# A change to a kernel

A Trainium2 kernel in raw Bass. Each change is traced through the code before it is run; then its result is given, and at the end why.

## The inputs

From the reference program:

~~~python
kernel_name = 'mk_cond_seq_d2_seqx_r8_a44a9b'
~~~

The reference program's inputs, by name, type and shape:

~~~text
x: float32 [16, 128, 128]
cond_1024: float32 [16, 128]
mask_BxS_bk1: bool [16, 128]
L0_cond_norm1_w: float32 [128]
L0_cond_film1_w: float32 [128, 256]
L0_cond_film1_b: float32 [256]
L0_cond_q_w: float32 [128, 128]
L0_cond_q_b: float32 [128]
L0_cond_k_w: float32 [128, 128]
L0_cond_k_b: float32 [128]
L0_cond_v_w: float32 [128, 128]
L0_cond_v_b: float32 [128]
L0_cond_proj_w: float32 [128, 128]
L0_cond_proj_b: float32 [128]
L0_cond_norm2_w: float32 [128]
L0_cond_film2_w: float32 [128, 256]
L0_cond_film2_b: float32 [256]
L0_cond_mlp_w1: float32 [128, 512]
L0_cond_mlp_b1: float32 [512]
L0_cond_mlp_w2: float32 [512, 128]
L0_cond_mlp_b2: float32 [128]
L1_cond_qkv_w: float32 [384, 128]
L1_cond_qkv_b: float32 [384]
L1_cond_proj_w: float32 [128, 128]
L1_cond_proj_b: float32 [128]
L1_cond_fc1_w: float32 [512, 128]
L1_cond_fc1_b: float32 [512]
L1_cond_fc2_w: float32 [128, 512]
L1_cond_fc2_b: float32 [128]
L1_cond_ada_w: float32 [768, 128]
L1_cond_ada_b: float32 [768]
~~~

## The kernel

This version passes the check below.

~~~python
from contextlib import ExitStack
import concourse.bass as bass
from concourse import mybir
F32 = mybir.dt.float32
F32R = mybir.dt.float32r
BF16 = mybir.dt.bfloat16
I32 = mybir.dt.int32
ALU = mybir.AluOpType
ACT = mybir.ActivationFunctionType
AX = mybir.AxisListType
B, N, C = 16, 128, 128
H, HD = 16, 8
F = 4 * C
FC = F // C
G = 4
EPS = 1e-6
MASKED = -1e9
MASK_ROW, MAX_ROW = HD, HD + 1
TILE = 32
LEAD = 7
_W = [("cond", B), ("film1", 2 * C), ("film2", 2 * C), ("cols0", 16), ("q", C), ("k", C), ("vt", C),
      ("proj", C), ("x_end", 0), ("mlp1", F), ("mlp2", F), ("m_end", 0), ("ada", 6 * C),
      ("cols1", 16), ("q1", C), ("k1", C), ("v1", C), ("proj1", C), ("fc1", F), ("fc2", F)]
W_AT, _n = {}, 0
for _name, _size in _W:
    W_AT[_name] = _n
    _n += _size
W_ALL = _n
_R = [("proj_b", C), ("mlp_b2", C), ("proj1_b", C), ("fc2_b", C), ("gate_b", 2 * C)]
R_AT, _n = {}, 0
for _name, _size in _R:
    R_AT[_name] = _n
    _n += _size
R_ALL = _n
def build(nc, x, weights, rows, mask, gates, out):
    with ExitStack() as ctx:
        def sb(name, shape, dt=F32):
            return ctx.enter_context(nc.sbuf_tensor(name, shape, dt))
        def sem(name):
            return ctx.enter_context(nc.semaphore(name))
        W = sb("W", [128, W_ALL])
        R = sb("R", [128, R_ALL])
        xs = sb("xs", [N, B, C])
        xb = sb("xb", [N, B, C])
        agg = sb("agg", [N, G, 2])
        mean = sb("mean", [N, 2, B])
        rstd = sb("rstd", [N, 4, B])
        var_eps = sb("var_eps", [N, 4, B])
        mean_sq = sb("mean_sq", [N, G])
        bn = sb("bn", [N, G, 6])
        bn_c = sb("bn_c", [N, 6])
        agg_c = sb("agg_c", [N, 2])
        half = sb("half", [N, B])
        ident = sb("ident", [128, 128])
        xn = [sb(f"xn{u}", [N, G, C]) for u in range(2)]
        hT = [sb(f"hT{u}", [C, G, N]) for u in range(2)]
        scale = sb("scale", [C, 4, B])
        shift = sb("shift", [C, 4, B])
        shared = sb("shared", [128, 8, G, N])
        qT, kT, v0, p0 = ([shared[:, 2 * n + u] for u in range(2)] for n in range(4))
        pT0 = [sb(f"apT{u}", [N, G, N]) for u in range(2)]
        amax = sb("amax", [N, 2, G])
        aden = sb("aden", [N, 2, G])
        arden = sb("arden", [N, 2, G])
        wvp = sb("wvp", [C, C])
        bias_a = sb("bias_a", [N, C])
        bcol = sb("bcol", [C, N])
        hid = [sb(f"hid{u}", [128, FC, G, N]) for u in range(2)]
        gmul = [sb(f"gmul{u}", [N, G, C]) for u in range(2)]
        cond_e = sb("cond_e", [C, B])
        cond_s = sb("cond_s", [C, B])
        cond_r = sb("cond_r", [C, B])
        silu = sb("silu", [C, B])
        gate_rows = sb("gate_rows", [B, 2, C])
        gate = sb("gate", [N, B, 2, C])
        pbias1 = sb("pbias1", [N, C])
        bcol1 = sb("bcol1", [C, N])
        gtmp = sb("gtmp", [N, G, C])
        mask_i = gate[:, 0:B // 2].rearrange("n b g c -> n (b g c)").bitcast(I32)
        mask_b = sb("mask_b", [128, B, N], BF16)
        mask_ri = sb("mask_ri", [B, N], I32)
        aug = sb("aug", [B, 3, N])
        aug_rows = nc.dram_tensor("aug_rows", (3, B, N), F32, kind="Internal").ap()
        spare = sb("spare", [N, 1])
        xc = [sb(f"xc{u}", [N, C]) for u in range(4)]
        hc = [sb(f"hc{u}", [C, G, N]) for u in range(2)]
        q_sb, k_sb = pT0
        q_pad = sb("q_pad", [128, 4, B, N])
        k_pad = sb("k_pad", [128, 4, B, N])
        vx = [sb(f"vx{u}", [N, G, 8 * 64]) for u in range(2)]
        nm = [sb(f"nm{u}", [N, 16]) for u in range(2)]
        nmT = [sb(f"nmT{u}", [16, N]) for u in range(2)]
        pT = [shared[:, 4 * u:4 * u + 4] for u in range(2)]
        oT = [sb(f"oT{u}", [128, 2, N]) for u in range(2)]
        rden = [sb(f"rden{u}", [N, 16]) for u in range(2)]
        on = [sb(f"on{u}", [N, 16, HD]) for u in range(2)]
        onT = [sb(f"onT{u}", [C, N]) for u in range(2)]
        attn = [sb(f"attn{u}", [N, C]) for u in range(2)]
        gated = [sb(f"gated{u}", [N, C]) for u in range(2)]
        ps = ctx.enter_context(nc.psum_tensor("ps", [128, 8, 512], F32))
        def bank(i):
            return ps[:, i, :].rearrange("p (g n) -> p g n", g=G)
        def w(name, size=C, at=0):
            a = W_AT[name] + at
            return W[:, a:a + size]
        def row(name, size=C, at=0):
            a = R_AT[name] + at
            return R[:, a:a + size]
        def col(name, j):
            return w(name, 1, j)
        COL = {"q_b": 0, "k_b": 1, "v_b": 2, "n1": 3, "n2": 4, "film1": 5, "film2": 7, "mlp_b1": 9}
        COL1 = {"ada": 0, "v_b": 6, "fc1": 7, "q_b": 11, "k_b": 12}
        names = """x_in0 x_in1 x_in2 x_in3 w_film w_attn0 w_ada w_mlp0 w_block1 rows_in mask_in mask_rin gate_out gate_in y_out
            ident_ok half_ok spare_ok stats_ok film_mm film_one film_ok silu_e silu_one silu_ok
            ada_mm ada_ok gate_ok  wvp_mm wvp_ok bias_ok bcol_ok pbias_ok pad_zero aug_ok aug_out aug_in maskb_ok c_vinit
            a_pow a_xn a_xb a_T a_h a_Q a_K a_V a_qT a_kT a_v a_S a_max a_exp a_PT a_pT a_PV a_rden a_res
            b_pow b_xn b_xb b_T b_h b_M1 b_gelu b_M2 b_res
            c_pow c_xb c_gp c_xc c_Tx c_h c_Q c_K c_V c_q c_k c_v c_qs c_ks
            c_S c_max c_NT c_nm c_nms0 c_nms1 c_T c_exp c_PV c_oT c_T2 c_rden c_on c_T3 c_onT c_pr c_at c_ga c_res c_st
            d_pow d_xn d_xb d_T d_h d_M1 d_gelu d_M2 d_gm d_gp d_res""".split()
        s = {n: sem(n) for n in names}
        PER_GROUP = 2 * G + 2
        def stats_end(k, g):
            return PER_GROUP * (G * k + g + 1)
        UP = (2, 3, 0, 1)
        K_BANK = (7, 6, 6, 6)
        V_BANK = (4, 6, 6, 6)
        block = ctx.enter_context(nc.Block())
        @block.sync
        def _(sp):
            sp.dma_start(xs[:, 0:G], x[:, 0:G]).then_inc(s["x_in0"], 16)
            for n, (a, b) in enumerate((("q", "x_end"), ("ada", "q1"), ("mlp1", "m_end"), ("q1", None))):
                a, b = W_AT[a], W_AT[b] if b else W_ALL
                sp.dma_start(W[:, a:b], weights[:, a:b]).then_inc(s[("w_attn0", "w_ada", "w_mlp0", "w_block1")[n]], 16)
                if n == 0:
                    for g in range(1, 4):
                        sp.dma_start(xs[:, G * g:G * g + G], x[:, G * g:G * g + G]).then_inc(s[f"x_in{g}"], 16)
            sp.wait_ge(s["pad_zero"], 2)
            sp.wait_ge(s["aug_ok"], 3)
            sp.dma_start(aug_rows.rearrange("k b n -> b k n"), aug[:]).then_inc(s["aug_out"], 16)
            sp.wait_ge(s["aug_out"], 16)
            for k, (to, at) in enumerate(((q_pad, MASK_ROW), (k_pad, MASK_ROW), (k_pad, MAX_ROW))):
                sp.dma_start(to[at:128:TILE].rearrange("r t b n -> r t (b n)"),
                             aug_rows[k].rearrange("b n -> (b n)").partition_broadcast(4).unsqueeze(1)
                             .broadcast_to((4, 4, B * N))).then_inc(s["aug_in"], 16)
            sp.wait_ge(s["gate_ok"], 1)
            sp.dma_start(gates, gate_rows[:].rearrange("b g c -> b (g c)")).then_inc(s["gate_out"], 16)
            sp.wait_ge(s["gate_out"], 16)
            sp.wait_ge(s["maskb_ok"], 1)
            sp.dma_start(gate[:], gates.rearrange("b f -> (b f)").partition_broadcast(128)).then_inc(s["gate_in"], 16)
            def spread(to, of, g, signal):
                for r in range(4):
                    sp.dma_start(to[TILE * r:TILE * r + HD, :, G * g:G * g + G], of[TILE * r:TILE * r + TILE])\
                        .then_inc(s[signal], 16)
            def spread_q(g):
                sp.wait_ge(s["c_q"], g + 1)
                spread(q_pad, q_sb, g, "c_qs")
            def spread_k(g):
                sp.wait_ge(s["c_k"], g + 1)
                spread(k_pad, k_sb, g, "c_ks")
            def shift(b):
                sp.wait_ge(s["c_nm"], b + 1)
                sp.dma_start(q_pad[MAX_ROW:128:TILE, :, b], nmT[b % 2][:]).then_inc(s["c_nms" + "01"[b % 2]], 16)
            spread_q(0)
            spread_k(0)
            for b in range(B):
                shift(b)
                if b + G < B and b % G == 0:
                    spread_q(b // G + 1)
                if b + G < B and b % G == 1:
                    spread_k(b // G + 1)
            for n, (b, size) in enumerate(((0, G), (G, G), (2 * G, G), (3 * G, 2), (3 * G + 2, 2))):
                sp.wait_ge(s["d_res"], n + 1)
                sp.dma_start(out[:, b:b + size], xs[:, b:b + size]).then_inc(s["y_out"], 16)
            sp.wait_ge(s["y_out"], 5 * 16)
        @block.tensor
        def _(pe):
            mm = nc.tensor.matmul
            def transposes(dst, src, signal):
                for j in range(G):
                    ins = nc.tensor.transpose(dst[:, j], src[:, j], ident[:])
                ins.then_inc(signal, 1)
            def a_norm(g):
                pe.wait_ge(s["a_xn"], g + 1)
                transposes(bank(0), xn[g % 2], s["a_T"])
            def a_qk(g, n):
                if n == 0:
                    pe.wait_ge(s["a_h"], g + 1)
                mm(ps[:, 1 + n, :], w("qk"[n]), hT[g % 2][:], start=True, stop=True).then_inc(s[("a_Q", "a_K")[n]], 1)
            def a_value(g):
                pe.wait_ge(s["wvp_ok"], 1)
                for j in range(G):
                    ins = mm(bank(3)[:, j], hT[g % 2][:, j], wvp[:], start=True, stop=True, skip_group_check=True)
                ins.then_inc(s["a_V"], 1)
            def a_scores(g):
                u = g % 2
                pe.wait_ge(s["a_qT"], g + 1)
                pe.wait_ge(s["a_kT"], g + 1)
                for j in range(G):
                    ins = mm(bank(4 + 3 * u)[:, j], qT[u][:, j], kT[u][:, j], start=True, stop=True, skip_group_check=True)
                ins.then_inc(s["a_S"], 1)
                pe.wait_ge(s["a_v"], g + 1)
            def a_turn(g):
                pe.wait_ge(s["a_exp"], G * (g + 1))
                transposes(bank(5), p0[g % 2], s["a_PT"])
            def a_weighted(g):
                pe.wait_ge(s["a_pT"], g + 1)
                if g:
                    pe.wait_ge(s["a_res"], G * g)
                for j in range(G):
                    ins = mm(bank(6)[:, j], pT0[g % 2][:, j], v0[g % 2][:, j], start=True, stop=True, skip_group_check=True)
                ins.then_inc(s["a_PV"], 1)
            def m_norm(p, g, t_bank):
                pe.wait_ge(s[p + "xn"], g + 1)
                if g:
                    pe.wait_ge(s[p + "h"], g)
                transposes(bank(t_bank), xn[g % 2], s[p + "T"])
            def m_up(p, g, w1, h_bank, chunks=range(FC), some=slice(None)):
                for f in chunks[some]:
                    if f == chunks[0]:
                        pe.wait_ge(s[p + "h"], g + 1)
                    if g:
                        pe.wait_ge(s[p + "gelu"], FC * (g - 1) + chunks.index(f) + 1)
                    mm(ps[:, h_bank + f, :], w(w1, C, C * f), hT[g % 2][:], start=True, stop=True).then_inc(s[p + "M1"], 1)
            def m_down(p, g, w2, o_bank, js=range(G)):
                pe.wait_ge(s[p + "gelu"], FC * (g + 1))
                if p == "b_" and g:
                    pe.wait_ge(s["b_res"], g)
                if p == "d_" and g > 1:
                    pe.wait_ge(s["d_gm"], g - 1)
                for j in js:
                    for f in range(FC):
                        ins = mm(bank(o_bank)[:, j], hid[g % 2][:, f, j], w(w2, C, C * f),
                                 start=(f == 0), stop=(f == FC - 1), skip_group_check=True)
                    if j == G - 1 or (p == "d_" and j == G // 2 - 1):
                        ins.then_inc(s[p + "M2"], 1)
            def turn_x(b):
                pe.wait_ge(s["c_xc"], b + 1)
                nc.tensor.transpose(ps[:, 6, N * (b % G):N * (b % G) + N], xc[b % 4][:], ident[:]).then_inc(s["c_Tx"], 1)
            def project_q(g):
                pe.wait_ge(s["c_h"], G * (g + 1))
                mm(ps[:, 6, :], w("q1"), hc[g % 2][:], start=True, stop=True).then_inc(s["c_Q"], 1)
            def project_k(g):
                mm(ps[:, K_BANK[g], :], w("k1"), hc[g % 2][:], start=True, stop=True).then_inc(s["c_K"], 1)
            def project_v(g):
                for j in range(G):
                    ins = mm(bank(V_BANK[g])[:, j], hc[g % 2][:, j], w("v1"), start=True, stop=True,
                             skip_group_check=True)
                ins.then_inc(s["c_V"], 1)
            def scores(b):
                if b % G == 0:
                    pe.wait_ge(s["c_qs"], 64 * (b // G + 1))
                    pe.wait_ge(s["c_ks"], 64 * (b // G + 1))
                if b:
                    pe.wait_ge(s["c_max"], 2 * b)
                if b > 1:
                    pe.wait_ge(s["c_exp"], 2 * (b - 2) + 1)
                for t in range(4):
                    for r in range(4):
                        some = slice(TILE * r, TILE * r + TILE)
                        ins = mm(bank(r)[:, t], q_pad[some, t, b], k_pad[some, t, b], start=True, stop=True,
                                 skip_group_check=True)
                ins.then_inc(s["c_S"], 1)
            def scores_t(b):
                pe.wait_ge(s["c_nms" + "01"[b % 2]], 16 * (b // 2 + 1))
                if b + 1 < B:
                    pe.wait_ge(s["c_max"], 2 * (b + 1) + 1)
                else:
                    pe.wait_ge(s["c_exp"], 2 * (b - 1) + 1)
                if b == 0:
                    pe.wait_ge(s["b_res"], 4)
                    pe.wait_ge(s["c_v"], 1)
                else:
                    pe.wait_ge(s["c_oT"], b)
                if b > 1:
                    pe.wait_ge(s["c_onT"], b - 1)
                for t in range(4):
                    for r in range(4):
                        some = slice(TILE * r, TILE * r + TILE)
                        ins = mm(bank((0, 1, 4, 5)[r])[:, t], k_pad[some, t, b], q_pad[some, t, b], start=True, stop=True,
                                 skip_group_check=True)
                ins.then_inc(s["c_T"], 1)
            def turn_maxima(b):
                pe.wait_ge(s["c_max"], 2 * b + 2)
                nc.tensor.transpose(ps[0:16, 7, 3 * N:4 * N], nm[b % 2][:], ident[:]).then_inc(s["c_NT"], 1)
            def weighted(b):
                pe.wait_ge(s["c_exp"], 2 * b + 2)
                pe.wait_ge(s["c_v"], b // G + 1)
                v = vx[b // G % 2][:, b % G].rearrange("n (e j s c) -> n e j s c", e=2, j=4, s=2)
                p = pT[b % 2].rearrange("n (e s) j q -> n e j s q", e=2)
                for e in range(2):
                    for s2 in range(2):
                        for j in range(4):
                            ins = mm(ps[32 * j:32 * j + 32, 5, N * e:N * e + N], v[:, e, j, s2], p[:, e, j, s2],
                                     start=(s2 == 0), stop=(s2 == 1), skip_group_check=True)
                ins.then_inc(s["c_PV"], 1)
            def back_a(b):
                pe.wait_ge(s["c_oT"], b + 1)
                if b:
                    pe.wait_ge(s["c_at"], b)
                for e in range(2):
                    ins = nc.tensor.transpose(ps[:, 7, 128 * e:128 * e + 128], oT[b % 2][:, e], ident[:])
                ins.then_inc(s["c_T2"], 1)
            def back_b(b):
                pe.wait_ge(s["c_on"], b + 1)
                pe.wait_ge(s["c_exp"], min(2 * (b + 1) + 2, 2 * B))
                nc.tensor.transpose(ps[:, 4, 0:N], on[b % 2][:].rearrange("n h d -> n (h d)"), ident[:]).then_inc(s["c_T3"], 1)
            def back_c(b):
                pe.wait_ge(s["c_onT"], b + 1)
                pe.wait_ge(s["c_nm"], min(b + 3, B))
                pe.wait_ge(s["c_on"], min(b + 1, B))
                mm(ps[:, 7, 3 * N:3 * N + C], onT[b % 2][:], w("proj1"), start=True, stop=True).then_inc(s["c_pr"], 1)
            def step(b):
                if b < B:
                    scores(b)
                if 0 <= b - 3 < B:
                    back_b(b - 3)
                if 0 <= b - 2 < B:
                    weighted(b - 2)
                if b and b + LEAD < B:
                    if b % G == 1:
                        pe.wait_ge(s["c_q"], b // G + 2)
                    elif b % G == 2:
                        pe.wait_ge(s["c_k"], b // G + 2)
                    elif b % G == 3:
                        pe.wait_ge(s["c_v"], b // G + 2)
                    turn_x(b + LEAD)
                if 0 <= b - 3 < B:
                    back_c(b - 3)
                if b == B:
                    m_up("d_", 0, "fc1", 0, UP, slice(0, 2))
                if 0 <= b - 1 < B:
                    scores_t(b - 1)
                if 0 <= b - 2 < B:
                    back_a(b - 2)
                if b < B:
                    turn_maxima(b)
                if b % G < 3 and b // G + 1 < B // G:
                    g = b // G + 1
                    pe.wait_ge(s["c_h"], min(b + LEAD + 1, B))
                    if b % G == 0:
                        project_q(g)
                    elif b % G == 1:
                        pe.wait_ge(s["c_q"], g + 1)
                        project_k(g)
                    else:
                        pe.wait_ge(s["c_k"], g + 1)
                        project_v(g)
            pe.wait_ge(s["w_film"], 16)
            for j in range(4):
                ins = mm(ps[:, 7, B * j:B * j + B], w(("film1", "film2")[j // 2], C, C * (j % 2)), w("cond", B),
                         start=(j == 0), stop=True, skip_group_check=True)
            ins.then_inc(s["film_mm"], 1)
            pe.wait_ge(s["ident_ok"], 2)
            a_norm(0)
            pe.wait_ge(s["w_attn0"], 16)
            mm(ps[:, 6, 0:C], w("vt"), w("proj"), start=True, stop=True).then_inc(s["wvp_mm"], 1)
            pe.wait_ge(s["bcol_ok"], 1)
            mm(ps[:, 5, 0:C], bcol[:], w("proj"), start=True, stop=True).then_inc(s["wvp_mm"], 1)
            a_qk(0, 0)
            a_norm(1)
            a_qk(0, 1)
            a_value(0)
            a_scores(0)
            for g in range(3):
                a_qk(g + 1, 0)
                a_qk(g + 1, 1)
                a_value(g + 1)
                if g < 2:
                    a_norm(g + 2)
                if g == 0:
                    pe.wait_ge(s["bias_ok"], 1)
                a_turn(g)
                if g == 2:
                    m_norm("b_", 0, 4)
                a_scores(g + 1)
                a_weighted(g)
            pe.wait_ge(s["w_mlp0"], 16)
            m_up("b_", 0, "mlp1", 0)
            a_turn(3)
            m_norm("b_", 1, 4)
            a_weighted(3)
            pe.wait_ge(s["w_ada"], 16)
            pe.wait_ge(s["silu_ok"], 1)
            for n, j in enumerate((1, 4, 0, 3)):
                ins = mm(ps[:, 7, B * n:B * n + B], w("ada", C, C * j), silu[:], start=(n == 0), stop=True,
                         skip_group_check=True)
            for n, j in enumerate((2, 5)):
                mm(ps[0:B, 7, C * n + C:C * n + 2 * C], silu[:], w("ada", C, C * j), start=False, stop=True,
                   skip_group_check=True)
            pe.wait_ge(s["w_block1"], 16)
            pe.wait_ge(s["bcol_ok"], 2)
            mm(ps[:, 7, 3 * C:4 * C], bcol1[:], w("proj1"), start=False, stop=True, skip_group_check=True)\
                .then_inc(s["ada_mm"], 1)
            m_down("b_", 0, "mlp2", 5)
            m_up("b_", 1, "mlp1", 0)
            m_norm("b_", 2, 4)
            m_up("b_", 2, "mlp1", 0)
            m_norm("b_", 3, 4)
            pe.wait_ge(s["a_res"], B)
            for b in range(G):
                turn_x(b)
            m_down("b_", 1, "mlp2", 5)
            project_q(0)
            pe.wait_ge(s["pbias_ok"], 1)
            project_k(0)
            m_up("b_", 3, "mlp1", 0)
            project_v(0)
            m_down("b_", 2, "mlp2", 5)
            pe.wait_ge(s["c_q"], 1)
            for b in range(G, 2 * G):
                turn_x(b)
            m_down("b_", 3, "mlp2", 5)
            pe.wait_ge(s["c_vinit"], 4)
            pe.wait_ge(s["aug_in"], 3 * 16)
            pe.wait_ge(s["b_gelu"], FC * 4)
            for b in range(B):
                step(b)
            pe.wait_ge(s["c_v"], B // G)
            m_norm("d_", 0, 6)
            pe.wait_ge(s["c_max"], 2 * B)
            step(B)
            m_norm("d_", 1, 6)
            pe.wait_ge(s["c_exp"], 2 * B - 1)
            m_up("d_", 0, "fc1", 0, UP, slice(2, 4))
            step(B + 1)
            m_up("d_", 1, "fc1", 0, UP, slice(0, 2))
            step(B + 2)
            m_up("d_", 1, "fc1", 0, UP, slice(2, 4))
            m_norm("d_", 2, 6)
            pe.wait_ge(s["c_at"], B)
            m_down("d_", 0, "fc2", 7)
            m_up("d_", 2, "fc1", 0, UP)
            m_norm("d_", 3, 6)
            m_down("d_", 1, "fc2", 5)
            m_up("d_", 3, "fc1", 0, UP)
            m_down("d_", 2, "fc2", 7)
            m_down("d_", 3, "fc2", 5, range(2))
            m_down("d_", 3, "fc2", 6, range(2, 4))
        @block.scalar
        def _(act):
            a = nc.scalar.activation
            act.dma_start(W[:, 0:W_AT["q"]], weights[:, 0:W_AT["q"]]).then_inc(s["w_film"], 16)
            act.dma_start(R[:, :], rows.partition_broadcast(128)).then_inc(s["rows_in"], 16)
            act.dma_start(mask_i, mask.rearrange("b n -> (b n)").partition_broadcast(128)).then_inc(s["mask_in"], 16)
            act.dma_start(mask_ri[:], mask).then_inc(s["mask_rin"], 16)
            act.wait_ge(s["w_film"], 16)
            a(cond_e[:], w("cond", B), ACT.Exp, scale=-1.0).then_inc(s["silu_e"], 1)
            def affine(p, g, k, src):
                act.wait_ge(s[p + "T"], g + 1)
                for j in range(G):
                    b = G * g + j
                    ins = a(hT[g % 2][:, j], src[:, j], ACT.Identity, bias=shift[:, k, b:b + 1],
                            scale=scale[:, k, b:b + 1])
                ins.then_inc(s[p + "h"], 1)
            def a_kv(g):
                act.wait_ge(s["a_K"], g + 1)
                a(kT[g % 2][:], bank(2), ACT.Identity, bias=col("cols0", COL["k_b"])).then_inc(s["a_kT"], 1)
                act.wait_ge(s["a_V"], g + 1)
                a(v0[g % 2][:], bank(3), ACT.Copy).then_inc(s["a_v"], 1)
            def a_exp(g):
                u = g % 2
                act.wait_ge(s["a_max"], g + 1)
                for j in range(G):
                    a(p0[u][:, j], bank(4 + 3 * u)[:, j], ACT.Exp, bias=amax[:, u, j:j + 1],
                      accum_out=aden[:, u, j:j + 1]).then_inc(s["a_exp"], 1)
            act.wait_ge(s["film_ok"], 2)
            affine("a_", 0, 0, bank(0))
            act.wait_ge(s["wvp_mm"], 1)
            a(wvp[:], ps[:, 6, 0:C], ACT.Copy).then_inc(s["wvp_ok"], 1)
            affine("a_", 1, 0, bank(0))
            a_kv(0)
            a_exp(0)
            for g in range(1, 4):
                a_kv(g)
                if g < 3:
                    affine("a_", g + 1, 0, bank(0))
                else:
                    affine("b_", 0, 1, bank(4))
                a_exp(g)
            def gelus(p, g, func, bcols, bat, h_bank, chunks=range(FC), some=slice(None)):
                for f in chunks[some]:
                    act.wait_ge(s[p + "M1"], FC * g + chunks.index(f) + 1)
                    if g > 1:
                        act.wait_ge(s[p + "M2"], (g - 1) * (2 if p == "d_" else 1))
                    a(hid[g % 2][:, f], bank(h_bank + f), func, bias=col(bcols, bat + f)).then_inc(s[p + "gelu"], 1)
            gelus("b_", 0, ACT.Gelu, "cols0", COL["mlp_b1"], 0)
            affine("b_", 1, 1, bank(4))
            gelus("b_", 1, ACT.Gelu, "cols0", COL["mlp_b1"], 0)
            affine("b_", 2, 1, bank(4))
            gelus("b_", 2, ACT.Gelu, "cols0", COL["mlp_b1"], 0)
            affine("b_", 3, 1, bank(4))
            def front_h(b):
                act.wait_ge(s["c_Tx"], {0: G, G: LEAD + 1}.get(b, b + 1))
                act.wait_ge(s["ada_ok"], 1)
                a(hc[b // G % 2][:, b % G], bank(6)[:, b % G], ACT.Identity, bias=shift[:, 2, b:b + 1],
                  scale=scale[:, 2, b:b + 1]).then_inc(s["c_h"], 1)
            def front_k(g):
                act.wait_ge(s["c_K"], g + 1)
                if g:
                    act.wait_ge(s["c_ks"], 64 * g)
                a(k_sb[:], bank(K_BANK[g]), ACT.Identity, bias=col("cols1", COL1["k_b"])).then_inc(s["c_k"], 1)
            def front_v(g):
                act.wait_ge(s["c_V"], g + 1)
                v = ps[:, V_BANK[g], :].rearrange("n (a k d) -> n a k d", k=2, d=HD)
                slots = vx[g % 2][:].rearrange("n b (a z) -> n (b a) z", z=64)
                for k in range(2):
                    ins = a(slots[:, :, 48 * k:48 * k + HD], v[:, :, k], ACT.Copy)
                ins.then_inc(s["c_v"], 1)
            def weights_of(b, e):
                act.wait_ge(s["c_T"], b + 1)
                a(pT[b % 2][:, 2 * e:2 * e + 2], ps[:, 4 * e:4 * e + 2, :].rearrange("n r (t q) -> n r t q", t=4),
                  ACT.Exp, scale=HD ** -0.5).then_inc(s["c_exp"], 1)
            def turned_o(b):
                act.wait_ge(s["c_T3"], b + 1)
                a(onT[b % 2][:], ps[:, 4, 0:N], ACT.Copy).then_inc(s["c_onT"], 1)
            def back_o(b):
                act.wait_ge(s["c_PV"], b + 1)
                a(oT[b % 2][:], ps[:, 5, 0:2 * N].rearrange("p (e n) -> p e n", e=2), ACT.Copy).then_inc(s["c_oT"], 1)
            def projected(b):
                act.wait_ge(s["c_pr"], b + 1)
                if b > 1:
                    act.wait_ge(s["c_ga"], b - 1)
                a(attn[b % 2][:], ps[:, 7, 3 * N:3 * N + C], ACT.Copy).then_inc(s["c_at"], 1)
            def step(b):
                if 0 <= b - 2 < B - 1:
                    weights_of(b - 2, 1)
                if b % G == 2 and b // G + 1 < B // G:
                    front_k(b // G + 1)
                elif b % G == 3 and b // G + 1 < B // G:
                    front_v(b // G + 1)
                if 0 <= b - 3 < B:
                    turned_o(b - 3)
                if 0 <= b - 2 < B:
                    back_o(b - 2)
                if b and b + LEAD < B:
                    front_h(b + LEAD)
                if 0 <= b - 3 < B:
                    projected(b - 3)
                if 0 <= b - 1 < B:
                    weights_of(b - 1, 0)
            gelu = ACT.Gelu_apprx_tanh
            def d_gelus(g, some=slice(None)):
                gelus("d_", g, gelu, "cols1", COL1["fc1"], 0, UP, some)
            for b in range(G):
                front_h(b)
            front_k(0)
            gelus("b_", 3, ACT.Gelu, "cols0", COL["mlp_b1"], 0)
            act.wait_ge(s["c_vinit"], 2)
            front_v(0)
            for b in range(G, 2 * G):
                front_h(b)
            act.wait_ge(s["spare_ok"], 1)
            a(spare[:], spare[:], ACT.Exp)
            for b in range(B):
                step(b)
            affine("d_", 0, 3, bank(6))
            step(B)
            weights_of(B - 1, 1)
            affine("d_", 1, 3, bank(6))
            d_gelus(0, slice(0, 1))
            step(B + 1)
            d_gelus(0, slice(1, 2))
            step(B + 2)
            d_gelus(0, slice(2, 4))
            d_gelus(1)
            affine("d_", 2, 3, bank(6))
            d_gelus(2)
            affine("d_", 3, 3, bank(6))
            d_gelus(3)
        @block.vector
        def _(dve):
            v = nc.vector
            v.memset(half[:], -0.5).then_inc(s["half_ok"], 1)
            v.memset(spare[:], 0.0).then_inc(s["spare_ok"], 1)
            v.memset(q_pad[:].rearrange("p t b n -> p (t b n)"), 0.0).then_inc(s["pad_zero"], 1)
            def statistics(k, g):
                ok = s["stats_ok"]
                base = stats_end(k, g) - PER_GROUP
                if base:
                    dve.wait_ge(ok, base)
                for j in range(G):
                    v.bn_stats(bn[:, j], xs[:, G * g + j]).then_inc(ok, 1)
                for j in range(G):
                    dve.wait_ge(ok, base + j + 1)
                    v.bn_aggr(agg[:, j], bn[:, j]).then_inc(ok, 1)
                ve = var_eps[:, k, G * g:G * g + G]
                dve.wait_ge(ok, base + 2 * G)
                if k < 2:
                    v.tensor_tensor(mean_sq[:], agg[:, :, 0], agg[:, :, 0], ALU.mult).then_inc(ok, 1)
                    dve.wait_ge(ok, base + 2 * G + 1)
                    v.scalar_tensor_tensor(out=ve, in0=agg[:, :, 1], scalar=EPS, in1=mean_sq[:], op0=ALU.add, op1=ALU.add)\
                        .then_inc(ok, 1)
                else:
                    v.tensor_copy(mean[:, 0, G * g:G * g + G], agg[:, :, 0]).then_inc(ok, 1)
                    v.tensor_scalar(ve, agg[:, :, 1], EPS, None, ALU.add).then_inc(ok, 1)
            def d_norm(g):
                dve.wait_ge(s["d_pow"], g + 1)
                if g > 1:
                    dve.wait_ge(s["d_T"], g - 1)
                for j in range(G):
                    b = G * g + j
                    ins = v.tensor_scalar(xn[g % 2][:, j], xs[:, b], mean[:, 1, b:b + 1], rstd[:, 3, b:b + 1],
                                          ALU.subtract, ALU.mult)
                ins.then_inc(s["d_xn"], 1)
            dve.wait_ge(s["x_in0"], 16)
            statistics(0, 0)
            dve.wait_ge(s["film_mm"], 1)
            for k, c in enumerate(("film1", "film2")):
                v.tensor_scalar(scale[:, k, :], ps[:, 7, 2 * B * k:2 * B * k + B], col("cols0", COL[c]), 1.0,
                                ALU.add, ALU.add).then_inc(s["film_one"], 1)
                v.tensor_scalar(shift[:, k, :], ps[:, 7, 2 * B * k + B:2 * B * k + 2 * B],
                                col("cols0", COL[c] + 1), None, ALU.add).then_inc(s["film_one"], 1)
            dve.wait_ge(s["film_one"], 4)
            for k, n in enumerate(("n1", "n2")):
                v.tensor_scalar(scale[:, k, :], scale[:, k, :], col("cols0", COL[n]), None, ALU.mult)\
                    .then_inc(s["film_ok"], 1)
            dve.wait_ge(s["x_in1"], 16)
            statistics(0, 1)
            dve.wait_ge(s["wvp_mm"], 2)
            dve.wait_ge(s["rows_in"], 16)
            v.tensor_tensor(bias_a[:], ps[:, 5, 0:C], row("proj_b"), ALU.add).then_inc(s["bias_ok"], 1)
            dve.wait_ge(s["x_in2"], 16)
            statistics(0, 2)
            def a_q(g):
                dve.wait_ge(s["a_Q"], g + 1)
                v.tensor_scalar(qT[g % 2][:], bank(1), col("cols0", COL["q_b"]), C ** -0.5, ALU.add, ALU.mult)\
                    .then_inc(s["a_qT"], 1)
            def a_max(g):
                u = g % 2
                dve.wait_ge(s["a_S"], g + 1)
                v.tensor_reduce(amax[:, u, :], bank(4 + 3 * u), AX.X, ALU.max, negate=True).then_inc(s["a_max"], 1)
            def a_turn(g):
                dve.wait_ge(s["a_PT"], g + 1)
                v.tensor_copy(pT0[g % 2][:], bank(5)).then_inc(s["a_pT"], 1)
            def a_residual(g):
                u = g % 2
                dve.wait_ge(s["a_exp"], G * (g + 1))
                v.reciprocal(arden[:, u, :], aden[:, u, :]).then_inc(s["a_rden"], 1)
                dve.wait_ge(s["a_rden"], g + 1)
                dve.wait_ge(s["a_xb"], g + 1)
                dve.wait_ge(s["a_PV"], g + 1)
                for j in range(G):
                    b = G * g + j
                    v.scalar_tensor_tensor(out=xs[:, b], in0=bank(6)[:, j], scalar=arden[:, u, j:j + 1], in1=xb[:, b],
                                           op0=ALU.mult, op1=ALU.add).then_inc(s["a_res"], 1)
            a_q(0)
            dve.wait_ge(s["x_in3"], 16)
            statistics(0, 3)
            a_max(0)
            for g in range(4):
                if g < 3:
                    a_q(g + 1)
                elif g == 3:
                    statistics(1, 2)
                a_turn(g)
                if g in (1, 2):
                    statistics(1, g - 1)
                if g < 3:
                    a_max(g + 1)
                a_residual(g)
                dve.wait_ge(s["a_res"], G * (g + 1))
                if g == 0:
                    dve.wait_ge(s["silu_e"], 1)
                    v.tensor_scalar(cond_s[:], cond_e[:], 1.0, None, ALU.add).then_inc(s["silu_one"], 1)
                    dve.wait_ge(s["silu_one"], 1)
                    v.reciprocal(cond_r[:], cond_s[:]).then_inc(s["silu_one"], 1)
                    dve.wait_ge(s["silu_one"], 2)
                    v.tensor_tensor(silu[:], w("cond", B), cond_r[:], ALU.mult).then_inc(s["silu_ok"], 1)
            statistics(1, 3)
            def b_residual(g):
                b = G * g
                dve.wait_ge(s["b_M2"], g + 1)
                dve.wait_ge(s["b_xb"], g + 1)
                v.tensor_tensor(xs[:, b:b + G], bank(5), xb[:, b:b + G], ALU.add).then_inc(s["b_res"], 1)
                dve.wait_ge(s["b_res"], g + 1)
            def d_residual(g, j, n):
                b = G * g + j
                dve.wait_ge(s["d_M2"], 2 * g + (j + n) // 2)
                rows = slice(j, j + n)
                o = bank(6 if n < G and j else (7, 5)[g % 2])[:, rows]
                v.tensor_tensor(gmul[g % 2][:, rows], o, gate[:, b:b + n, 1, :], ALU.mult).then_inc(s["d_gm"], 1)
                dve.wait_ge(s["d_gm"], g + 1 + j // 2)
                dve.wait_ge(s["d_xb"], g + 1)
                v.tensor_tensor(xs[:, b:b + n], gmul[g % 2][:, rows], xb[:, b:b + n], ALU.add).then_inc(s["d_res"], 1)
            dve.wait_ge(s["ada_mm"], 1)
            for n, j in enumerate((1, 4, 0, 3)):
                dst = scale[:, 2 + n, :] if n < 2 else shift[:, n, :]
                ins = v.tensor_scalar(dst, ps[:, 7, B * n:B * n + B], col("cols1", COL1["ada"] + j),
                                      1.0 if n < 2 else 0.0, ALU.add, ALU.add)
            ins.then_inc(s["ada_ok"], 1)
            v.tensor_tensor(gate_rows[:].rearrange("b g c -> b (g c)"), ps[0:B, 7, C:3 * C], row("gate_b", 2 * C)[0:B, :],
                            ALU.add).then_inc(s["gate_ok"], 1)
            v.tensor_tensor(pbias1[:], ps[:, 7, 3 * C:4 * C], row("proj1_b"), ALU.add).then_inc(s["pbias_ok"], 1)
            b_residual(0)
            statistics(2, 0)
            def front_q(g):
                dve.wait_ge(s["c_Q"], g + 1)
                dve.wait_ge(s["maskb_ok"], 1)
                if g:
                    dve.wait_ge(s["c_qs"], 64 * g)
                v.scalar_tensor_tensor(out=q_sb[:], in0=bank(6), scalar=col("cols1", COL1["q_b"]),
                                       in1=mask_b[:, G * g:G * g + G], op0=ALU.add, op1=ALU.mult).then_inc(s["c_q"], 1)
            def maxima(b):
                dve.wait_ge(s["c_S"], b + 1)
                for e in range(2):
                    v.tensor_reduce(nm[b % 2][:, 8 * e:8 * e + 8],
                                    ps[:, 2 * e:2 * e + 2, :].rearrange("n r (t k) -> n (r t) k", t=4), AX.X, ALU.max,
                                    negate=True).then_inc(s["c_max"], 1)
            def turned_max(b):
                dve.wait_ge(s["c_NT"], b + 1)
                v.tensor_copy(nmT[b % 2][:], ps[0:16, 7, 3 * N:4 * N]).then_inc(s["c_nm"], 1)
            def normalise(b):
                o = ps[:, 7, 0:256].rearrange("n (h z) -> n h z", z=16)
                dve.wait_ge(s["c_T2"], b + 1)
                v.reciprocal(rden[b % 2][:], o[:, :, HD]).then_inc(s["c_rden"], 1)
                dve.wait_ge(s["c_rden"], b + 1)
                v.tensor_tensor(on[b % 2][:], o[:, :, 0:HD], rden[b % 2][:].unsqueeze(2).broadcast_to((N, 16, HD)), ALU.mult)\
                    .then_inc(s["c_on"], 1)
            def next_statistics(b):
                dve.wait_ge(s["c_res"], b + 1)
                v.bn_stats(bn_c[:], xs[:, b]).then_inc(s["c_st"], 1)
                dve.wait_ge(s["c_st"], 4 * b + 1)
                v.bn_aggr(agg_c[:], bn_c[:]).then_inc(s["c_st"], 1)
                dve.wait_ge(s["c_st"], 4 * b + 2)
                v.tensor_scalar(var_eps[:, 3, b:b + 1], agg_c[:, 1:2], EPS, None, ALU.add).then_inc(s["c_st"], 1)
                v.tensor_copy(mean[:, 1, b:b + 1], agg_c[:, 0:1]).then_inc(s["c_st"], 1)
            def step(b):
                if b < B:
                    maxima(b)
                    turned_max(b)
                if 0 <= b - 2 < B:
                    normalise(b - 2)
                if b % G == 0 and b // G + 1 < B // G:
                    front_q(b // G + 1)
                if 0 <= b - 4 < B:
                    next_statistics(b - 4)
            b_residual(1)
            front_q(0)
            statistics(2, 1)
            b_residual(2)
            statistics(2, 2)
            b_residual(3)
            statistics(2, 3)
            for b in range(B - 1):
                step(b)
            d_norm(0)
            step(B - 1)
            d_norm(1)
            for b in range(B, B + 4):
                step(b)
                if b == B + 1:
                    d_norm(2)
            d_norm(3)
            for g in range(3):
                d_residual(g, 0, G)
            d_residual(3, 0, 2)
            d_residual(3, 2, 2)
        @block.gpsimd
        def _(pool):
            p = nc.gpsimd
            p.memset(ident[:], 0.0).then_inc(s["ident_ok"], 1)
            pool.wait_ge(s["ident_ok"], 1)
            p.affine_select(out=ident[:], in_=ident[:], compare_op=ALU.not_equal, fill=1.0, base=0,
                            pattern=[[-1, 128]], channel_multiplier=1).then_inc(s["ident_ok"], 1)
            p.memset(aug[:, 2, :], 1.0).then_inc(s["aug_ok"], 1)
            p.memset(k_pad[:].rearrange("p t b n -> p (t b n)"), 0.0).then_inc(s["pad_zero"], 1)
            def root(k, g, signal):
                if k < 3:
                    pool.wait_ge(s["stats_ok"], stats_end(k, g))
                else:
                    pool.wait_ge(s["c_st"], 4 * G * (g + 1))
                pool.wait_ge(s["half_ok"], 1)
                p.tensor_tensor(rstd[:, k, G * g:G * g + G], var_eps[:, k, G * g:G * g + G], half[:, 0:G], ALU.pow)\
                    .then_inc(signal, 1)
            def bias_add(g, bias, signal):
                b = G * g
                p.tensor_tensor(xb[:, b:b + G], xs[:, b:b + G], bias.unsqueeze(1).broadcast_to((N, G, C)), ALU.add)\
                    .then_inc(signal, 1)
            def norm(k, g, p_):
                root(k, g, s[p_ + "pow"])
                pool.wait_ge(s[p_ + "pow"], g + 1)
                if g > 1:
                    pool.wait_ge(s[p_ + "T"], g - 1)
                elif k == 1:
                    pool.wait_ge(s["a_T"], g + 3)
                for j in range(G):
                    b = G * g + j
                    ins = p.tensor_scalar(xn[g % 2][:, j], xs[:, b], rstd[:, k, b:b + 1], 0.0, ALU.mult, ALU.add)
                ins.then_inc(s[p_ + "xn"], 1)
            norm(0, 0, "a_")
            pool.wait_ge(s["ident_ok"], 2)
            pool.wait_ge(s["w_film"], 16)
            p.tensor_scalar(bcol[:], ident[:], 0.0, col("cols0", COL["v_b"]), ALU.mult, ALU.add).then_inc(s["bcol_ok"], 1)
            norm(0, 1, "a_")
            pool.wait_ge(s["bias_ok"], 1)
            bias_add(0, bias_a[:], s["a_xb"])
            norm(0, 2, "a_")
            bias_add(1, bias_a[:], s["a_xb"])
            norm(0, 3, "a_")
            bias_add(2, bias_a[:], s["a_xb"])
            bias_add(3, bias_a[:], s["a_xb"])
            for u in range(2):
                p.memset(vx[u][:].rearrange("n b z -> n (b z)"), 0.0).then_inc(s["c_vinit"], 1)
            pool.wait_ge(s["c_vinit"], 2)
            for t in vx:
                for k in range(2):
                    z = t[:].rearrange("n b (a z) -> n (b a) z", z=64)[:, :, 48 * k + HD:48 * k + HD + 1]
                    ins = p.memset(z, 1.0)
                ins.then_inc(s["c_vinit"], 1)
            def next_bias(g):
                pool.wait_ge(s["a_res"], G * (g + 1))
                bias_add(g, row("mlp_b2"), s["b_xb"])
            pool.wait_ge(s["rows_in"], 16)
            norm(1, 0, "b_")
            next_bias(0)
            pool.wait_ge(s["w_ada"], 16)
            p.tensor_scalar(bcol1[:], ident[:], 0.0, col("cols1", COL1["v_b"]), ALU.mult, ALU.add).then_inc(s["bcol_ok"], 1)
            pool.wait_ge(s["mask_rin"], 16)
            p.tensor_scalar(aug[:, 0, :], mask_ri[:], 1.0, 0.0, ALU.mult, ALU.add).then_inc(s["aug_ok"], 1)
            p.tensor_scalar(aug[:, 1, :], mask_ri[:], -MASKED, MASKED, ALU.mult, ALU.add).then_inc(s["aug_ok"], 1)
            norm(1, 1, "b_")
            next_bias(1)
            pool.wait_ge(s["mask_in"], 16)
            p.tensor_scalar(mask_b[:].rearrange("p b n -> p (b n)"), mask_i, 1.0, 0.0,
                            ALU.mult, ALU.add).then_inc(s["maskb_ok"], 1)
            norm(1, 2, "b_")
            next_bias(2)
            norm(1, 3, "b_")
            next_bias(3)
            def front_x(b):
                pool.wait_ge(s["c_pow"], b // G + 1)
                if b > 3:
                    pool.wait_ge(s["c_Tx"], b - 3)
                p.tensor_scalar(xc[b % 4][:], xs[:, b], mean[:, 0, b:b + 1], rstd[:, 2, b:b + 1], ALU.subtract, ALU.mult)\
                    .then_inc(s["c_xc"], 1)
            def prepare(b):
                p.tensor_tensor(gtmp[:, b % 2], gate[:, b, 0, :], pbias1[:], ALU.mult).then_inc(s["c_gp"], 1)
                pool.wait_ge(s["c_gp"], b + 1)
                p.tensor_tensor(xb[:, b], xs[:, b], gtmp[:, b % 2], ALU.add).then_inc(s["c_xb"], 1)
            def residual(b):
                pool.wait_ge(s["c_at"], b + 1)
                p.tensor_tensor(gated[b % 2][:], attn[b % 2][:], gate[:, b, 0, :], ALU.mult).then_inc(s["c_ga"], 1)
                pool.wait_ge(s["c_ga"], b + 1)
                pool.wait_ge(s["c_xb"], b + 1)
                p.tensor_tensor(xs[:, b], gated[b % 2][:], xb[:, b], ALU.add).then_inc(s["c_res"], 1)
            for b in range(LEAD + 1):
                if b % G == 0:
                    root(2, b // G, s["c_pow"])
                front_x(b)
            pool.wait_ge(s["gate_in"], 16)
            pool.wait_ge(s["pbias_ok"], 1)
            for b in range(B + 3):
                if b + LEAD + 1 < B:
                    if (b + LEAD + 1) % G == 0:
                        root(2, (b + LEAD + 1) // G, s["c_pow"])
                    front_x(b + LEAD + 1)
                if b < B:
                    prepare(b)
                if 0 <= b - 3 < B:
                    residual(b - 3)
                    if (b - 3) % G == 0 and b > 3:
                        root(3, (b - 3) // G - 1, s["d_pow"])
            def d_bias(g):
                b = G * g
                pool.wait_ge(s["c_res"], b + G)
                p.tensor_tensor(gtmp[:], gate[:, b:b + G, 1, :], row("fc2_b").unsqueeze(1).broadcast_to((N, G, C)),
                                ALU.mult).then_inc(s["d_gp"], 1)
                pool.wait_ge(s["d_gp"], g + 1)
                p.tensor_tensor(xb[:, b:b + G], xs[:, b:b + G], gtmp[:], ALU.add).then_inc(s["d_xb"], 1)
                pool.wait_ge(s["d_xb"], g + 1)
            d_bias(0)
            root(3, 3, s["d_pow"])
            for g in range(1, 4):
                d_bias(g)
def kernel(**inputs):
    import numpy as np
    import concourse.bacc as bacc
    from concourse.bass_utils import run_bass_kernel_spmd
    a = {k: np.asarray(v) for k, v in inputs.items()}
    l0 = {k[8:]: v for k, v in a.items() if k.startswith("L0_cond_")}
    l1 = {k[8:]: v for k, v in a.items() if k.startswith("L1_cond_")}
    def columns(*vectors):
        cols = np.concatenate([v.reshape(-1, 128) for v in vectors]).T
        return np.concatenate([cols, np.zeros((128, 16 - cols.shape[1]), np.float32)], axis=1)
    r, d, t = np.meshgrid(np.arange(4), np.arange(HD), np.arange(4), indexing="ij")
    order = ((r // 2 * 8 + 2 * t + r % 2) * HD + d).reshape(-1)
    packed = {
        "cond": a["cond_1024"].T, "film1": l0["film1_w"], "film2": l0["film2_w"],
        "cols0": columns(l0["q_b"], l0["k_b"], l0["v_b"], l0["norm1_w"], l0["norm2_w"], l0["film1_b"],
                         l0["film2_b"], l0["mlp_b1"]),
        "q": l0["q_w"], "k": l0["k_w"], "vt": l0["v_w"].T, "proj": l0["proj_w"], "mlp1": l0["mlp_w1"],
        "mlp2": l0["mlp_w2"].reshape(FC, 128, C).transpose(1, 0, 2).reshape(128, F),
        "ada": l1["ada_w"].T,
        "cols1": columns(l1["ada_b"], l1["qkv_b"][2 * C:], l1["fc1_b"], l1["qkv_b"][order], l1["qkv_b"][C + order]),
        "q1": l1["qkv_w"][order].T, "k1": l1["qkv_w"][C + order].T, "v1": l1["qkv_w"][2 * C:].T,
        "proj1": l1["proj_w"].T, "fc1": l1["fc1_w"].T,
        "fc2": l1["fc2_w"].T.reshape(FC, 128, C).transpose(1, 0, 2).reshape(128, F),
    }
    ada_b = l1["ada_b"].reshape(6, C)
    in_map = {
        "x": np.ascontiguousarray(a["x"].transpose(1, 0, 2)),
        "weights": np.ascontiguousarray(np.concatenate([packed[n] for n, size in _W if size], axis=1)),
        "rows": np.concatenate([l0["proj_b"], l0["mlp_b2"], l1["proj_b"], l1["fc2_b"],
                                ada_b[2], ada_b[5]]),
        "mask": a["mask_BxS_bk1"].astype(np.int32),
    }
    nc = bacc.Bacc("TRN2", target_bir_lowering=False, num_devices=1)
    aps = [nc.dram_tensor(n, v.shape, mybir.dt.from_np(v.dtype), kind="ExternalInput").ap() for n, v in in_map.items()]
    gates = nc.dram_tensor("gates", (B, 2 * C), F32, kind="Internal").ap()
    out = nc.dram_tensor("out", (N, B, C), F32, kind="ExternalOutput").ap()
    build(nc, *aps, gates, out)
    result = run_bass_kernel_spmd(nc, [in_map], core_ids=[0])
    return np.ascontiguousarray(result.results[0]["out"].transpose(1, 0, 2))
~~~

## The check

Each version is built for the chip and then run in the instruction-level simulator with its race detector on. The run must end, and the outputs must be finite and agree with the reference within bounds. A version can fail by a data race, a semaphore race, a deadlock, NaN or inf, wrong values, a read of memory that it has not written, or a refusal by the build. The simulator fills memory that was never written with NaN and refuses most reads of bytes that still belong to an earlier tile. The race detector takes semaphore waits and drains, with what follows from them, as order. Queue order serves between TensorE's matmuls and transposes, except in the row-tile case below; on another engine it does not order a compute instruction's write after an earlier compute instruction's read, whatever the distance. It also counts as data races, when nothing orders them, two engines on one PSUM bank and 32-partition quadrant, reads included; two matmuls from different row tiles of one tiling mode into one bank and quadrant; and two Pool instructions in which different Q7 cores both read or both write the same 16 partitions, the cores being counted from each operand's start partition. A wait on an engine's compute instruction covers its earlier compute instructions. Most reads of SBUF or PSUM bytes last written under another tensor's name are refused, padding included.

## Change 1, to the kernel above

~~~diff
--- before.py
+++ after.py
@@ -272,8 +272,6 @@
                     pe.wait_ge(s["c_v"], 1)
                 else:
                     pe.wait_ge(s["c_oT"], b)
-                if b > 1:
-                    pe.wait_ge(s["c_onT"], b - 1)
                 for t in range(4):
                     for r in range(4):
                         some = slice(TILE * r, TILE * r + TILE)
@@ -297,26 +295,29 @@
             def back_a(b):
                 pe.wait_ge(s["c_oT"], b + 1)
                 if b:
-                    pe.wait_ge(s["c_at"], b)
+                    pe.wait_ge(s["c_at"], b - 1 if b < B - 2 else b)
+                    pe.wait_ge(s["c_onT"], b)
                 for e in range(2):
                     ins = nc.tensor.transpose(ps[:, 7, 128 * e:128 * e + 128], oT[b % 2][:, e], ident[:])
                 ins.then_inc(s["c_T2"], 1)
             def back_b(b):
                 pe.wait_ge(s["c_on"], b + 1)
-                pe.wait_ge(s["c_exp"], min(2 * (b + 1) + 2, 2 * B))
-                nc.tensor.transpose(ps[:, 4, 0:N], on[b % 2][:].rearrange("n h d -> n (h d)"), ident[:]).then_inc(s["c_T3"], 1)
+                nc.tensor.transpose(ps[:, 7, 2 * N:3 * N], on[b % 2][:].rearrange("n h d -> n (h d)"), ident[:]).then_inc(s["c_T3"], 1)
             def back_c(b):
                 pe.wait_ge(s["c_onT"], b + 1)
-                pe.wait_ge(s["c_nm"], min(b + 3, B))
-                pe.wait_ge(s["c_on"], min(b + 1, B))
+                pe.wait_ge(s["c_nm"], min(b + 4, B))
                 mm(ps[:, 7, 3 * N:3 * N + C], onT[b % 2][:], w("proj1"), start=True, stop=True).then_inc(s["c_pr"], 1)
             def step(b):
                 if b < B:
                     scores(b)
-                if 0 <= b - 3 < B:
+                if b >= B:
                     back_b(b - 3)
+                    if b == B:
+                        back_c(B - 4)
                 if 0 <= b - 2 < B:
                     weighted(b - 2)
+                if 0 <= b - 3 < B - 3:
+                    back_b(b - 3)
                 if b and b + LEAD < B:
                     if b % G == 1:
                         pe.wait_ge(s["c_q"], b // G + 2)
@@ -325,7 +326,9 @@
                     elif b % G == 3:
                         pe.wait_ge(s["c_v"], b // G + 2)
                     turn_x(b + LEAD)
-                if 0 <= b - 3 < B:
+                if 0 <= b - 4 < B - 4:
+                    back_c(b - 4)
+                if b >= B:
                     back_c(b - 3)
                 if b == B:
                     m_up("d_", 0, "fc1", 0, UP, slice(0, 2))
@@ -513,7 +516,9 @@
                   ACT.Exp, scale=HD ** -0.5).then_inc(s["c_exp"], 1)
             def turned_o(b):
                 act.wait_ge(s["c_T3"], b + 1)
-                a(onT[b % 2][:], ps[:, 4, 0:N], ACT.Copy).then_inc(s["c_onT"], 1)
+                if b:
+                    act.wait_ge(s["c_pr"], b)
+                a(onT[b % 2][:], ps[:, 7, 2 * N:3 * N], ACT.Copy).then_inc(s["c_onT"], 1)
             def back_o(b):
                 act.wait_ge(s["c_PV"], b + 1)
                 a(oT[b % 2][:], ps[:, 5, 0:2 * N].rearrange("p (e n) -> p e n", e=2), ACT.Copy).then_inc(s["c_oT"], 1)
@@ -529,13 +534,19 @@
                     front_k(b // G + 1)
                 elif b % G == 3 and b // G + 1 < B // G:
                     front_v(b // G + 1)
-                if 0 <= b - 3 < B:
+                if b == B:
+                    projected(B - 4)
+                if b >= B:
                     turned_o(b - 3)
                 if 0 <= b - 2 < B:
                     back_o(b - 2)
+                if 0 <= b - 3 < B - 3:
+                    turned_o(b - 3)
+                if 0 <= b - 4 < B - 4:
+                    projected(b - 4)
                 if b and b + LEAD < B:
                     front_h(b + LEAD)
-                if 0 <= b - 3 < B:
+                if b >= B:
                     projected(b - 3)
                 if 0 <= b - 1 < B:
                     weights_of(b - 1, 0)
@@ -733,7 +744,11 @@
                     normalise(b - 2)
                 if b % G == 0 and b // G + 1 < B // G:
                     front_q(b // G + 1)
-                if 0 <= b - 4 < B:
+                if 0 <= b - 5 < B and b < B:
+                    next_statistics(b - 5)
+                if b >= B:
+                    if b == B:
+                        next_statistics(B - 5)
                     next_statistics(b - 4)
             b_residual(1)
             front_q(0)
@@ -857,10 +872,11 @@
                     front_x(b + LEAD + 1)
                 if b < B:
                     prepare(b)
-                if 0 <= b - 3 < B:
-                    residual(b - 3)
-                    if (b - 3) % G == 0 and b > 3:
-                        root(3, (b - 3) // G - 1, s["d_pow"])
+                for k in (b - 4,) if b < B else (B - 4, B - 3) if b == B else (b - 3,):
+                    if k >= 0:
+                        residual(k)
+                        if k % G == 0 and k:
+                            root(3, k // G - 1, s["d_pow"])
             def d_bias(g):
                 b = G * g
                 pool.wait_ge(s["c_res"], b + G)
~~~

### Trace

1. The diff, hunk by hunk.
- scores_t: drops the c_onT wait (banks 0, 1, 4, 5).
- back_a: c_at becomes b-1 for b<14, else b; adds c_onT >= b (bank 7, columns 0:256).
- back_b: bank 4 becomes bank 7, 2N:3N; the c_exp wait goes.
- back_c: c_nm becomes min(b+4, 16); the c_on wait goes.
- PE step: back_b(b-3) follows weighted; back_c lags to b-4; step 16 runs back_b(13), back_c(12), weighted(14), back_c(13).
- turned_o: reads bank 7; new wait c_pr >= b.
- ACT step: back_o, turned_o(b-3), projected(b-4), front_h; step 16 runs projected(12), turned_o(13), back_o(14), projected(13).
- next_statistics lags to b-5, with 11 and 12 at step 16.
- Pool residual lags to b-4, with 12 and 13 at b=16; root(3) follows k.

2. Bank 4 after the move. Did the dropped c_onT wait protect anything else? Bank 4 in the loop is now written by scores_t and read by weights_of(.,1). scores_t(b) waits `s["c_oT"], b`, so back_o(b-1) is done; in ACT order weights_of(b-1,1) comes before it. Bank 5's back_o read is the same wait. Banks 0 and 1 rest on c_max >= 2(b+1)+1, and on scores' c_exp wait. The old c_exp wait in back_b kept bank 4 from weights_of; back_b no longer touches it. The onT and on buffers are taken up in step 5.

3. Bank 7 now has four PE writers, two ACT readers and two DVE readers, all touching quadrant 0, so every pair must be ordered. Middle trip b=8:
- PE: back_b(5), back_c(4), back_a(6), turn_maxima(8).
- ACT: turned_o(5), projected(4).
- DVE: turned_max(8), normalise(6).

Can back_b(5) meet an ACT read? Step 7's back_a(5) waited c_at >= 4 (projected(3)) and c_onT >= 5 (turned_o(4)), so all ACT reads of step 7 are over. Can it meet DVE? c_on >= 6 is normalise(5), behind turned_max(7) on DVE, and turned_max(8) needs c_NT from a later PE instruction. Both sides are shut.

back_c(4) waits c_onT >= 5 and c_nm >= 8. Could turned_o(5) be reading while it writes? `act.wait_ge(s["c_pr"], b)` is c_pr >= 5, which is back_c(4) itself, so ACT starts afterwards. The removed c_on wait is carried by back_b(5) directly before.

back_a(6) waits c_at >= 5 (projected(4)) and c_onT >= 6 (turned_o(5)). turn_maxima(8) follows in PE order. DVE's turned_max(8) waits c_NT >= 9, normalise(6) then c_T2 >= 7; no PE write to bank 7 follows until back_b(6) waits c_on >= 7. DVE and ACT reads are thus separated by back_a on one side and back_b on the other.

4. First trips. Step 3: back_b(0) waits c_on >= 1; turned_o(0) has no c_pr wait and no back_c exists yet; back_a(1) waits c_at >= 0, trivially met, and c_onT >= 1. Step 4: back_b(1), back_c(0) with c_onT >= 1 and c_nm >= 4, then turned_o(1) with c_pr >= 1, projected(0), and back_a(2) with c_at >= 1, c_onT >= 2. The pattern of step 3 holds from here.

5. Double buffers under the longer lag.
- onT: turned_o(5) overwrites the slot that back_c(3) read; c_pr >= 5 covers it.
- on: normalise(6) overwrites on[0], read by back_b(4) in PE step 7; c_T2 >= 7 comes from step 8.
- rden: normalise(6) overwrites what normalise(4)'s multiply read; back_b(4) waited c_on >= 5, and c_T2 comes after it.
- oT: back_o(6) waits c_PV >= 7, behind back_a(4).
- attn: c_ga >= b-1 still guards the slot.
- gated: Pool's mult(k) overwrites what add(k-2) read; residual(k-1) waited on c_ga >= k, a Pool instruction behind add(k-2). Running 12 and 13 back to back does not break that.

6. Last trips. Step 15: back_b(12), back_c(11), back_a(13) with 13<14, so c_at >= 12, c_onT >= 13. Step 16: back_b(13) has c_on >= 14, with ACT quiet through that back_a. back_c(12) has c_onT >= 13 and c_nm >= 16. ACT projected(12) waits c_pr >= 13, which covers back_b(13) too; then turned_o(13). back_c(13) waits c_onT >= 14, which covers projected(12), so its columns 3N:4N have been read. back_a(14) waits c_at >= 14: this is where the other arm of the conditional is needed, and it is there. Step 17: back_b(14) on c_on >= 15, back_c(14) on c_onT >= 15, projected(14), back_a(15) on c_at >= 15. Step 18: back_b(15), back_c(15). m_down("d_",0) on bank 7 waits c_at >= 16. Each index 0..15 runs once for back_b and back_c, and likewise on ACT.

7. Can the new waits form a cycle? In step 8, back_c(4) needs turned_o(4), in ACT step 7, which needs back_c(3), in PE step 7. back_a(6) needs projected(4), which needs back_c(4), already issued, and c_ga >= 3. front_h(15) now stands behind projected(4); its turn_x was issued earlier. In step 16 weighted(14) needs weights_of(14,1), first in ACT's step; back_c(13) needs projected(12) and turned_o(13), both fed by earlier PE instructions. m_up("d_",0) needs affine("d_",0), issued before ACT's step(16), and its m_norm precedes PE's step(16). No loop appears.

8. Bank 6: turn_x(b+8) in step b+1 against front_h(b+7). scores(b+1) waits c_exp >= 2(b-1)+1, weights_of(b-1,0), which ACT issues after front_h. The reorder keeps front_h before it.

9. Statistics and residuals. DVE steps 5..15 give 0..10; step 16 gives 11 and 12; 17, 18, 19 give 13, 14, 15. Pool gives 0..11 through b=15, then 12 and 13, 14, 15. root(3,0) at b=8 waits c_st >= 16, statistics(3) at DVE step 8, fed by residual(3) at Pool 7; PE step 8 needs front_x(15), issued at Pool 7. root(3,2) at b=16 waits c_st >= 48, statistics(11), needing only residual(11). statistics(12) needs residual(12), issued before that root. d_norm(2) after step 17 finds d_pow 3; m_norm("d_",2) after PE step 18 is not needed by DVE step 17.

10. Legality: a 128x128 fp32 transpose into bank 7 and an ACT read of PSUM are ordinary operands. The Trainium skill's PSUM page says a first_mm matmul clears only bits, not data, over its bank and quadrants; nothing in bank 7 accumulates across matmuls in PE's steps 0 to 18, so the neighbouring columns keep their values.

11. Weighing: no unordered pair, cycle, missing index or stale slot was found. The riskiest new access is turned_o's bank 7 read beside back_c(b-1); `act.wait_ge(s["c_pr"], b)` on one side and back_a's `pe.wait_ge(s["c_onT"], b)` on the other close it. The forecast is a pass.

Verdict before the run: it passes the check (chance of passing: 90 in 100).

### Result

The version passed the check. It also gave the right result on a Trainium2 chip.

## Why change 1 passed

A near version failed with a data race:

~~~text
PsumBankConflict: PSUM bank conflict (core 0): PE WRITE(ps) and the earlier DVE READ(ps) both use PSUM bank 7, partitions 0-31, and nothing orders them: the earlier instruction is DVE instruction #298 and engine PE is only synchronized with DVE instructions through #297.
Prior Instruction I-2708 : DVE Reciprocal wait:S[c_T2]>=14 out=[dt.float32@rden1_set:[[16, 128], [1, 16]]] in=[dt.float32@ps_set+3592:[[4096, 128], [16, 16]]]  update:S[c_rden]++1
[cut]
~~~

From that version to this one:

~~~diff
--- before.py
+++ after.py
@@ -312,7 +312,7 @@
                     scores(b)
                 if b >= B:
+                    back_b(b - 3)
                     if b == B:
                         back_c(B - 4)
-                    back_b(b - 3)
                 if 0 <= b - 2 < B:
                     weighted(b - 2)
~~~

The riskiest point is bank 7 at the drain. The change drops `pe.wait_ge(s["c_on"], min(b + 1, B))` from back_c, so its waits are only c_onT and c_nm. Ordering against normalise must come from the back_b issued before it, whose `pe.wait_ge(s["c_on"], b + 1)` covers normalise of the later index.

At step 16 this version issues back_b(13), which waits c_on >= 14, then back_c(12). That covers both the reciprocal and the multiply of normalise(13).

The near version issues back_c(12) first, with c_onT >= 13 and c_nm >= 16. On DVE step 15, turned_max(15) raises c_nm to 16, and normalise(13) starts only after it. The message fits: PE is synchronized "only" through #297, likely that copy, while #298 is a reciprocal waiting c_T2 >= 14, which is normalise(13). The unnamed PE write is likely back_c(12). Different columns do not help: the check's rule, which the PSUM page supports, is bank and 32-partition quadrant, reads included.

ACT is held out too: `act.wait_ge(s["c_pr"], b)` puts turned_o(13) after back_c(12), and back_a waits c_onT and c_at before it lets the next step's PE writes begin.

The trace in hindsight. The forecast was right, and steps 3 and 6 decided it: step 3 saw that back_b carries the removed c_on wait, and step 6 placed back_b(13), with c_on >= 14, before back_c(12). Step 3 has one false phrase, "by back_b(5) directly before": in step 8, turn_x(15) stands between back_b(5) and back_c(4). It writes bank 6, and PE order still carries the wait. Step 11 ranked the turned_o read beside back_c(b-1) as riskiest; the near run shows that back_c against normalise was at least as delicate. The pass settles the cycle question of step 7 in the simulator, and the separate chip run gave the right result. No step rested on left-out lines.

To carry over. When a wait is removed because an earlier instruction on the same queue carries it, check that this instruction comes first in every branch, the drain included, and that it covers every reader of the same PSUM bank and quadrant that may still be running.
